# A change to a kernel

A Trainium2 kernel in raw Bass. Each change is traced through the code before it is run; then its result is given, and at the end why.

## The inputs

The reference program's inputs, by name, type and shape:

~~~text
x: float32 [4, 256, 256]
cond_2048: float32 [4, 256]
L0_cond_rms_weight: float32 [256]
L0_cond_Wk: float32 [256, 256]
L0_cond_Wo: float32 [256, 256]
L0_cond_ln_gamma: float32 [256]
L0_cond_ln_beta: float32 [256]
L0_ffn_Wr: float32 [256, 8]
L0_ffn_We: float32 [8, 256, 256]
L0_ffn_be: float32 [8, 256]
~~~

## The kernel

This version passes the check below. Lines that stand in the diff are not repeated here, as marked.

~~~python
from contextlib import ExitStack
import concourse.bass as bass
from concourse import mybir
P = 128
F32 = mybir.dt.float32
F32R = mybir.dt.float32r
U32 = mybir.dt.uint32
ALU = mybir.AluOpType
ACT = mybir.ActivationFunctionType
AX_X = mybir.AxisListType.X
def adaln_ffn_kernel(
    nc: bass.Bass,
    x: bass.AP,
    cond: bass.AP,
    rms_weight: bass.AP,
    Wk: bass.AP,
    Wo: bass.AP,
    ln_gamma: bass.AP,
    ln_beta: bass.AP,
    Wr: bass.AP,
    We: bass.AP,
    be: bass.AP,
    out: bass.AP,
):
    B, S, H = x.shape
    E, _, F = We.shape
    N_BLOCKS = 8
    LAYER = 1
    EPS = 1e-6
    T = B * S // P
    C = H // P
    NB = B * N_BLOCKS
    PB = P // NB
    BP = P // B
# ... lines 35 to 40 stand in the diff
    halves = "(c p) -> c p"
    ctx = ExitStack()
    with ctx:
        def sb(name, shape, dt=F32):
            return ctx.enter_context(nc.sbuf_tensor(name, shape, dt))
        def sem(name):
            return ctx.enter_context(nc.semaphore(name))
        x_sb = sb("x_sb", [P, T, H])
        x1 = sb("x1", [P, T, H])
        out_sb = sb("out_sb", [P, T, F])
        wk_sb = sb("wk_sb", [P, C, H])
        wo_sb = sb("wo_sb", [P, C, H])
        wkT = sb("wkT", [P, C, H])
        woT = sb("woT", [P, C, H])
# ... lines 55 to 63 stand in the diff
        score_max = sb("score_max", [P, B])
        score_c = sb("score_c", [P, NB])
        prob = sb("prob", [P, NB])
        prob_sum = sb("prob_sum", [P, B])
        prob_rec = sb("prob_rec", [P, B])
        weighted = sb("weighted", [P, C, NB])
        attended = sb("attended", [P, C, B])
        att_bc = sb("att_bc", [P, C, P])
        ident = sb("ident", [P, P])
        ones = sb("ones", [P, P])
        blk_sel = sb("blk_sel", [P, NB])
        iota_e = sb("iota_e", [P, E])
# ... lines 76 to 82 stand in the diff
        y_b = sb("y_b", [P, T])
        y_c = sb("y_c", [P, T])
        rstd = sb("rstd", [P, T])
        z = sb("z", [P, 2, H])
        h32 = sb("h32", [P, 2, C, P])
        h_hi = sb("h_hi", [P, 2, C, P], F32R)
        h_lo = sb("h_lo", [P, 2, C, P], F32R)
        we_sb = sb("we_sb", [P, E, C, F])
        we_hi = sb("we_hi", [P, E, C, F], F32R)
        we_lo = sb("we_lo", [P, E, C, F], F32R)
# ... lines 93 to 99 stand in the diff
        is_2nd = sb("is_2nd", [P, 2, E])
        e_2nd = sb("e_2nd", [P, 2, 1])
        e_den = sb("e_den", [P, 2, 1])
# ... lines 103 to 128 stand in the diff
        wr_ready, we_hi_ready, we_lo_ready = sem("wr_ready"), sem("we_hi_ready"), sem("we_lo_ready")
        z_ready, zT_ready, h_ready = sem("z_ready"), sem("zT_ready"), sem("h_ready")
# ... lines 131 to 136 stand in the diff
        bank_free = [sem(f"bank_free{n}") for n in range(BANKS)]
        out_ready, stored = sem("out_ready"), sem("stored")
        block = ctx.enter_context(nc.Block())
        def half(vector, row):
            return vec_rows[C * row:C * (row + 1), :], vector.rearrange(halves, p=P)
        @block.sync
# ... lines 143 to 152 stand in the diff
            sp.wait_ge(stored, 16 * PAIRS)
        @block.gpsimd
# ... lines 155 to 160 stand in the diff
            nc.gpsimd.affine_select(out=ident[:], in_=ones[:], compare_op=ALU.is_equal, fill=0.0, base=0,
                                    pattern=[[-1, P]], channel_multiplier=1)
            nc.gpsimd.affine_select(out=blk_sel[:], in_=ones[:, 0:NB], compare_op=ALU.is_ge, fill=0.0, base=0,
                                    pattern=[[-PB, NB]], channel_multiplier=1).then_inc(pool_done, 1)
# ... lines 165 to 225 stand in the diff
                if not isinstance(u, int) or u >= 2:
                    act.wait_ge(lo_ready, u - 1)
                for c in range(C):
                    last = nc.scalar.activation(h32[:, s, c], ps_zT[:, c * P:(c + 1) * P], ACT.Identity,
                                                bias=vec[:, C + c:C + c + 1], scale=vec[:, c:c + 1])
                last.then_inc(h_ready, 1)
            def second_gate(u, s):
                act.wait_ge(top_ready, u + 1)
                nc.scalar.activation(e_2nd[:, s], top_v[:, s, 0:1], ACT.Exp, bias=top_v[:, s, 1:2],
# ... lines 235 to 241 stand in the diff
                    e = EB * n + j
                    last = nc.scalar.activation(stage[:, s, k + j], ring[n][:, j * F:(j + 1) * F], ACT.Copy,
                                                scale=gates[:, s, e:e + 1])
                last.then_inc(bank_free[n], 1)
# ... lines 246 to 268 stand in the diff
            with act.Fori(1, PAIRS - 1) as i:
                step(2 * i, 0, False)
                step(2 * i + 1, 1, False)
            step(T - 2, 0, False)
            step(T - 1, 1, True)
        @block.vector
        def _(dve):
            links = [0]
            def link(ins):
# ... lines 278 to 298 stand in the diff
                                    score_max[:].unsqueeze(2).to_broadcast([P, B, N_BLOCKS]),
                                    ALU.subtract).then_inc(score_ready, 1)
            dve.wait_ge(prob_ready, 1)
            nc.vector.tensor_reduce(prob_sum[:], prob[:].rearrange(by_seq, b=B), AX_X, ALU.add).then_inc(dve_done, 1)
            link(nc.vector.tensor_tensor(weighted[:], blkT[:], prob[:].unsqueeze(1).to_broadcast([P, C, NB]),
                                         ALU.mult))
            links[0] += 1
            dve.wait_ge(dve_done, links[0])
            nc.vector.reciprocal(prob_rec[:], prob_sum[:]).then_inc(dve_done, 1)
            links[0] += 1
            link(nc.vector.tensor_reduce(attended[:], weighted[:].rearrange("p c (b n) -> p c b n", b=B), AX_X, ALU.add))
            nc.vector.tensor_tensor(att_bc[:].rearrange("p c (b r) -> p c b r", b=B),
# ... lines 311 to 332 stand in the diff
                if not isinstance(u, int) or u >= 2:
                    dve.wait_ge(zT_ready, u - 1)
                nc.vector.tensor_scalar(z[:, s], x1[:, u], mv[:, u, 0:1], rstd[:, bass.ds(u, 1)],
# ... lines 336 to 341 stand in the diff
                dve.wait_ge(hi_ready, u + 1)
                nc.vector.tensor_sub(h_lo[:, s], h32[:, s], h_hi[:, s].bitcast(F32)).then_inc(lo_ready, 1)
# ... lines 344 to 353 stand in the diff
                                        ALU.is_equal).then_inc(dve_done, 1)
            def gate(u, s, done):
                dve.wait_ge(e_ready, u + 1)
                dve.wait_ge(dve_done, done + 2)
                nc.vector.tensor_scalar(e_den[:, s], e_2nd[:, s], 1.0, None, ALU.add).then_inc(dve_done, 1)
                nc.vector.scalar_tensor_tensor(out=e_both[:, s], in0=is_2nd[:, s], scalar=e_2nd[:, s], in1=is_1st[:, s],
                                               op0=ALU.mult, op1=ALU.add)
                dve.wait_ge(dve_done, done + 3)
# ... lines 362 to 367 stand in the diff
                    e = EB * n + j
                    before = x_sb[:, t] if e == 0 else acc[:, s]
                    ins = nc.vector.scalar_tensor_tensor(out=acc[:, s], in0=ring[n][:, j * F:(j + 1) * F],
                                                         scalar=gates[:, s, e:e + 1], in1=before,
                                                         op0=ALU.mult, op1=ALU.add)
                    if j < EB - 1:
                        ins.then_inc(dve_done, 1)
# ... lines 375 to 409 stand in the diff
                if not last:
                    top_two(t + 1, 1 - s, done + 2)
                    gate(t + 1, 1 - s, done + 2)
            STEP = SUMS + PREP
            step(0, 0, base, False)
            step(1, 1, base + STEP, False)
            with dve.Fori(1, PAIRS - 1) as i:
                step(2 * i, 0, base + STEP * (2 * i), False)
                step(2 * i + 1, 1, base + STEP * (2 * i + 1), False)
            step(T - 2, 0, base + STEP * (T - 2), False)
# ... lines 420 to 467 stand in the diff
                last = nc.tensor.matmul(ps_proj[:, 0:H], att_bc[:, c], woT[:, c], start=(c == 0), stop=(c == C - 1))
            last.then_inc(proj_ready, 1)
# ... lines 470 to 518 stand in the diff
                step(2 * i, 0, False)
                step(2 * i + 1, 1, False)
            step(T - 2, 0, False)
            step(T - 1, 1, True)
_INS = ['x', 'cond_2048', 'L0_cond_rms_weight', 'L0_cond_Wk', 'L0_cond_Wo', 'L0_cond_ln_gamma', 'L0_cond_ln_beta',
        'L0_ffn_Wr', 'L0_ffn_We', 'L0_ffn_be']
_OUTS = [((4, 256, 256), 'float32')]
def kernel(**inputs):
    import numpy as _np
    import concourse.bacc as _bacc
    from concourse import mybir as _mybir
    from concourse.bass_utils import run_bass_kernel_spmd as _run
    nc = _bacc.Bacc("TRN2", target_bir_lowering=False, num_devices=1)
    arrays, args = {}, []
    for name in _INS:
        a = _np.ascontiguousarray(inputs[name])
        arrays[f"in_{name}_dram"] = a
        args.append(nc.dram_tensor(f"in_{name}_dram", a.shape, _mybir.dt.from_np(a.dtype), kind="ExternalInput").ap())
    for i, (shape, dtype) in enumerate(_OUTS):
        dt = _mybir.dt.from_np(_np.dtype(dtype))
        args.append(nc.dram_tensor(f"out_{i}_dram", shape, dt, kind="ExternalOutput").ap())
    adaln_ffn_kernel(nc, *args)
    r = _run(nc, [arrays], core_ids=[0])
    got = tuple(r.results[0][f"out_{i}_dram"] for i in range(len(_OUTS)))
    return got[0]
~~~

## The check

Each version is built for the chip and then run in the instruction-level simulator with its race detector on. The run must end, and the outputs must be finite and agree with the reference within bounds. A version can fail by a data race, a semaphore race, a deadlock, NaN or inf, wrong values, a read of memory that it has not written, or a refusal by the build. The simulator fills memory that was never written with NaN and refuses most reads of bytes that still belong to an earlier tile. The race detector takes semaphore waits and drains, with what follows from them, as order. Queue order serves between TensorE's matmuls and transposes, except in the row-tile case below; on another engine it does not order a compute instruction's write after an earlier compute instruction's read, whatever the distance. It also counts as data races, when nothing orders them, two engines on one PSUM bank and 32-partition quadrant, reads included; two matmuls from different row tiles of one tiling mode into one bank and quadrant; and two Pool instructions in which different Q7 cores both read or both write the same 16 partitions, the cores being counted from each operand's start partition. A wait on an engine's compute instruction covers its earlier compute instructions. Most reads of SBUF or PSUM bytes last written under another tensor's name are refused, padding included.

## Change 1, to the kernel above

~~~diff
--- before.py
+++ after.py
@@ -35,6 +35,7 @@
     BANKS = E * F // 512
     EB = E // BANKS
     PAIRS = T // 2
+    Q = 32
     assert C == 2 and F == 256 and BANKS == 4 and EB == 2 and T == 8
     x_v = x.rearrange("b s h -> (b s) h").rearrange("(p t) h -> p t h", t=T)
     out_v = out.rearrange("b s h -> (b s) h").rearrange("(p t) h -> p t h", t=T)
@@ -55,9 +56,12 @@
         vec_rows = sb("vec_rows", [4 * C, P])
         vec = sb("vec", [P, 4 * C])
         kq = sb("kq", [P, C])
-        u_bc = sb("u_bc", [P, C, P])
+        u_sb = sb("u_sb", [P, C])
+        x_pair = sb("x_pair", [P, 2, 2, H])
+        x_sum = sb("x_sum", [P, H])
         blkT = sb("blkT", [P, C, NB])
-        key_sq = sb("key_sq", [P, C, NB])
+        to_sum = sb("to_sum", [P, C, 2, NB])
+        proj_sb = sb("proj_sb", [P, H])
         k_ln = sb("k_ln", [P, NB])
         k_rstd = sb("k_rstd", [P, NB])
         score = sb("score", [P, NB])
@@ -76,7 +80,6 @@
         eps = sb("eps", [P, 1])
         stats = sb("stats", [P, T, 6])
         mv = sb("mv", [P, T, 2])
-        var_e = sb("var_e", [P, T])
         v_ln = sb("v_ln", [P, T])
         y0 = sb("y0", [P, T])
         y_a = sb("y_a", [P, T])
@@ -93,7 +96,8 @@
         wr_sb = sb("wr_sb", [P, C, E])
         wr_hi = sb("wr_hi", [P, C, E], F32R)
         wr_lo = sb("wr_lo", [P, C, E], F32R)
-        be_sb = sb("be_sb", [E, F])
+        be_sb = sb("be_sb", [3 * Q, F])
+        be_3 = sb("be_3", [3 * Q, F], F32R)
         top_v = sb("top_v", [P, 2, 8])
         top_i = sb("top_i", [P, 2, 8], U32)
         is_1st = sb("is_1st", [P, 2, E])
@@ -103,26 +107,29 @@
         e_rec = sb("e_rec", [P, 2, 1])
         e_both = sb("e_both", [P, 2, E])
         gates = sb("gates", [P, 2, E])
-        gatesT = sb("gatesT", [E, 2, P])
+        gates_3 = sb("gates_3", [P, 2, 3 * Q])
+        gatesT = sb("gatesT", [3 * Q, 2, P], F32R)
         acc = sb("acc", [P, 2, F])
         stage = sb("stage", [P, 2, 5, F])
         part = sb("part", [P, 2, 4, F])
         bank = [ctx.enter_context(nc.psum_tensor(f"bank{n}", [P, 512], F32)) for n in range(8)]
         ring = bank[0:BANKS]
-        ps_zT, ps_bias, ps_small = bank[4], bank[5], bank[6]
-        ps_proj = bank[7]
+        ps_zT, ps_bias, ps_small, ps_proj = bank[4], bank[5], bank[6], bank[7]
+        LOGITS, GATES_T = slice(0, E), slice(P, 2 * P)
         x_in = [sem(f"x_in{i}") for i in range(PAIRS)]
         wk_in, wo_in, vec_in, wr_in, be_in = sem("wk_in"), sem("wo_in"), sem("vec_in"), sem("wr_in"), sem("be_in")
-        we_in = [sem(f"we_in{n}") for n in range(BANKS)]
+        we_in = [sem(f"we_in{e}") for e in range(E)]
         const_ready = sem("const_ready")
         pool_done, dve_done, act_done = sem("pool_done"), sem("dve_done"), sem("act_done")
         vecT_ready, vec_ready = sem("vecT_ready"), sem("vec_ready")
         wkT_raw, wkT_ready = sem("wkT_raw"), sem("wkT_ready")
         woT_raw, woT_ready = sem("woT_raw"), sem("woT_ready")
         kq_ready, u_raw, u_ready = sem("kq_ready"), sem("u_raw"), sem("u_ready")
-        blk_raw, blk0_ready, blk1_ready = sem("blk_raw"), sem("blk0_ready"), sem("blk1_ready")
-        keys_ready, dots_ready, key_sq_ready, key_ss_ready = (
-            sem("keys_ready"), sem("dots_ready"), sem("key_sq_ready"), sem("key_ss_ready"))
+        x_sum_ready, blk_raw, blk_ready = sem("x_sum_ready"), sem("blk_raw"), sem("blk_ready")
+        keys_ready, key_sq_ready, ub_ready, key_sums_ready = (
+            sem("keys_ready"), sem("key_sq_ready"), sem("ub_ready"), sem("key_sums_ready"))
+        proj_copied, x1_ready = sem("proj_copied"), sem("x1_ready")
+        h0_ready, zeros_ready, be_ready = sem("h0_ready"), sem("zeros_ready"), sem("be_ready")
         k_rstd_ready, score_ready, prob_ready = sem("k_rstd_ready"), sem("score_ready"), sem("prob_ready")
         att_ready, proj_ready = sem("att_ready"), sem("proj_ready")
         var_ready, y0_ready = sem("var_ready"), sem("y0_ready")
@@ -131,6 +138,7 @@
         hi_ready, lo_ready = sem("hi_ready"), sem("lo_ready")
         logits_ready, top_ready, e_ready, gates_ready = (
             sem("logits_ready"), sem("top_ready"), sem("e_ready"), sem("gates_ready"))
+        parts_ready = sem("parts_ready")
         gatesT_raw, gatesT_ready = sem("gatesT_raw"), sem("gatesT_ready")
         bias_ready, bias_staged = sem("bias_ready"), sem("bias_staged")
         bank_ready = [sem(f"bank_ready{n}") for n in range(BANKS)]
@@ -143,10 +151,9 @@
         def _(sp):
             for i in range(PAIRS):
                 sp.dma_start(x_sb[:, 2 * i:2 * i + 2, :], x_v[:, 2 * i:2 * i + 2, :]).then_inc(x_in[i], 16)
-            sp.dma_start(wo_sb[:], Wo.rearrange("(c p) h -> p c h", p=P)).then_inc(wo_in, 16)
             for n in range(BANKS):
                 for e in range(EB * n, EB * (n + 1)):
-                    sp.dma_start(we_sb[:, e], We[e].rearrange("(c p) f -> p c f", p=P)).then_inc(we_in[n], 16)
+                    sp.dma_start(we_sb[:, e], We[e].rearrange("(c p) f -> p c f", p=P)).then_inc(we_in[e], 16)
             with sp.Fori(0, PAIRS) as i:
                 sp.wait_ge(out_ready, 2 * i + 2)
                 sp.dma_start(out_v[:, bass.ds(2 * i, 2), :], out_sb[:, bass.ds(2 * i, 2), :]).then_inc(stored, 16)
@@ -155,6 +162,8 @@
         def _(pool):
             nc.gpsimd.memset(ones[:], 1.0).then_inc(pool_done, 1)
             nc.gpsimd.memset(eps[:], EPS)
+            nc.gpsimd.memset(be_sb[:], 0.0)
+            nc.gpsimd.memset(gates_3[:], 0.0).then_inc(zeros_ready, 1)
             nc.gpsimd.iota(iota_e[:], pattern=[[1, E]], base=0, channel_multiplier=0,
                            allow_small_or_imprecise_dtypes=True)
             pool.wait_ge(pool_done, 1)
@@ -165,61 +174,64 @@
             pool.wait_ge(pool_done, 2)
             nc.gpsimd.affine_select(out=blk_sel[:], in_=blk_sel[:], compare_op=ALU.is_ge, fill=0.0, base=PB - 1,
                                     pattern=[[PB, NB]], channel_multiplier=-1).then_inc(const_ready, 1)
-            for n in range(BANKS):
-                pool.wait_ge(we_hi_ready, n + 1)
-                es = slice(EB * n, EB * (n + 1))
-                nc.gpsimd.tensor_sub(we_lo[:, es], we_sb[:, es], we_hi[:, es].bitcast(F32)).then_inc(we_lo_ready, 1)
+            for row, vector in enumerate((ln_gamma, ln_beta, rms_weight, cond[LAYER])):
+                pool.dma_start(*half(vector, row)).then_inc(vec_in, 16)
+            pool.wait_ge(zeros_ready, 1)
+            for q in range(3):
+                pool.dma_start(be_sb[q * Q:q * Q + E, :], be).then_inc(be_in, 16)
+            pool.dma_start(wr_sb[:], Wr.rearrange("(c p) e -> p c e", p=P)).then_inc(wr_in, 16)
+            for e in range(E):
+                pool.wait_ge(we_hi_ready, e + 1)
+                nc.gpsimd.tensor_sub(we_lo[:, e], we_sb[:, e], we_hi[:, e].bitcast(F32)).then_inc(we_lo_ready, 1)
+            pool.wait_ge(proj_copied, 1)
+            for t in range(2, T):
+                nc.gpsimd.tensor_add(x1[:, t], x_sb[:, t], proj_sb[:]).then_inc(x1_ready, 1)
+            SUMS = 4
             def sum_up(t, s, done):
                 pool.wait_ge(bank_free[1], t + 1)
                 nc.gpsimd.tensor_add(part[:, s, 0], stage[:, s, 0], stage[:, s, 1]).then_inc(pool_done, 1)
+                pool.wait_ge(bank_free[2], t + 1)
+                pool.wait_ge(pool_done, done + 1)
+                nc.gpsimd.tensor_add(part[:, s, 1], acc[:, s], part[:, s, 0]).then_inc(pool_done, 1)
                 pool.wait_ge(bias_staged, t + 1)
-                pool.wait_ge(pool_done, done + 1)
-                nc.gpsimd.tensor_add(part[:, s, 1], stage[:, s, 2], part[:, s, 0]).then_inc(pool_done, 1)
-                pool.wait_ge(bank_free[2], t + 1)
                 pool.wait_ge(pool_done, done + 2)
-                nc.gpsimd.tensor_add(part[:, s, 2], acc[:, s], part[:, s, 1]).then_inc(pool_done, 1)
+                nc.gpsimd.tensor_add(part[:, s, 2], stage[:, s, 2], part[:, s, 1]).then_inc(pool_done, 1)
                 pool.wait_ge(bank_free[3], t + 1)
                 pool.wait_ge(pool_done, done + 3)
                 nc.gpsimd.tensor_add(part[:, s, 3], stage[:, s, 3], part[:, s, 2]).then_inc(pool_done, 1)
                 pool.wait_ge(pool_done, done + 4)
                 nc.gpsimd.tensor_add(out_sb[:, t, :], stage[:, s, 4], part[:, s, 3]).then_inc(out_ready, 1)
-            SUMS = 4
             with pool.Fori(0, PAIRS) as i:
                 sum_up(2 * i, 0, 2 + SUMS * (2 * i))
                 sum_up(2 * i + 1, 1, 2 + SUMS * (2 * i + 1))
         @block.scalar
         def _(act):
             act.dma_start(wk_sb[:], Wk.rearrange("(c p) h -> p c h", p=P)).then_inc(wk_in, 16)
-            for row, vector in enumerate((ln_gamma, ln_beta, rms_weight, cond[LAYER])):
-                act.dma_start(*half(vector, row)).then_inc(vec_in, 16)
-            act.dma_start(wr_sb[:], Wr.rearrange("(c p) e -> p c e", p=P)).then_inc(wr_in, 16)
-            act.dma_start(be_sb[:], be).then_inc(be_in, 16)
+            act.dma_start(wo_sb[:], Wo.rearrange("(c p) h -> p c h", p=P)).then_inc(wo_in, 16)
             nc.scalar.preload_act_table_set("natural_log_exp_and_others")
+            def high_weights(e):
+                act.wait_ge(we_in[e], 16)
+                nc.scalar.copy(we_hi[:, e], we_sb[:, e]).then_inc(we_hi_ready, 1)
             act.wait_ge(wkT_raw, 1)
             nc.scalar.activation(wkT[:].rearrange("p c h -> p (c h)"), bank[0][:], ACT.Identity).then_inc(wkT_ready, 1)
-            act.wait_ge(blk_raw, 1)
-            nc.scalar.activation(blkT[:, 1], bank[4][:, 0:NB], ACT.Identity).then_inc(blk1_ready, 1)
+            act.wait_ge(woT_raw, 1)
+            nc.scalar.activation(woT[:].rearrange("p c h -> p (c h)"), bank[1][:], ACT.Identity).then_inc(woT_ready, 1)
             act.wait_ge(keys_ready, 1)
-            nc.scalar.activation(key_sq[:], bank[5][:, 0:C * NB].rearrange("p (c n) -> p c n", c=C),
+            nc.scalar.activation(to_sum[:, :, 0], bank[5][:, 0:C * NB].rearrange("p (c n) -> p c n", c=C),
                                  ACT.Square).then_inc(key_sq_ready, 1)
-            act.wait_ge(key_ss_ready, 1)
-            nc.scalar.activation(k_ln[:], bank[7][:, 0:NB], ACT.Ln, bias=eps[:], scale=1.0 / H).then_inc(act_done, 1)
+            act.wait_ge(key_sums_ready, 1)
+            nc.scalar.activation(k_ln[:], bank[6][:, 0:NB], ACT.Ln, bias=eps[:], scale=1.0 / H).then_inc(act_done, 1)
             act.wait_ge(act_done, 1)
             nc.scalar.activation(k_rstd[:], k_ln[:], ACT.Exp, scale=-0.5).then_inc(k_rstd_ready, 1)
-            act.wait_ge(woT_raw, 1)
-            nc.scalar.activation(woT[:].rearrange("p c h -> p (c h)"), bank[1][:], ACT.Identity).then_inc(woT_ready, 1)
+            high_weights(0)
             act.wait_ge(score_ready, 1)
             nc.scalar.activation(prob[:], score_c[:], ACT.Exp).then_inc(prob_ready, 1)
-            def high_weights(n):
-                act.wait_ge(we_in[n], 16 * EB)
-                es = slice(EB * n, EB * (n + 1))
-                nc.scalar.copy(we_hi[:, es], we_sb[:, es]).then_inc(we_hi_ready, 1)
-            high_weights(0)
-            high_weights(1)
-            def rstd_start(k, done, t0, t1):
+            for e in range(1, 5):
+                high_weights(e)
+            def rstd_start(k, t0, t1):
                 act.wait_ge(var_ready, k)
                 nc.scalar.activation(v_ln[:, t0:t1], mv[:, t0:t1, 1], ACT.Ln, bias=eps[:]).then_inc(act_done, 1)
-                act.wait_ge(act_done, done)
+                act.wait_ge(act_done, k + 1)
                 nc.scalar.activation(y0[:, t0:t1], v_ln[:, t0:t1], ACT.Exp, scale=-0.5).then_inc(y0_ready, 1)
             def scale_shift(u, s):
                 act.wait_ge(zT_ready, u + 1)
@@ -235,7 +247,7 @@
                                      scale=-1.0).then_inc(e_ready, 1)
             def copy_gatesT(t, s):
                 act.wait_ge(gatesT_raw, t + 1)
-                nc.scalar.activation(gatesT[:, s], ps_small[0:E, 128:128 + P], ACT.Identity).then_inc(gatesT_ready, 1)
+                nc.scalar.activation(gatesT[:, s], ps_small[0:3 * Q, GATES_T], ACT.Identity).then_inc(gatesT_ready, 1)
             def gated(t, s, n, k):
                 act.wait_ge(bank_ready[n], t + 1)
                 for j in range(EB):
@@ -246,23 +258,30 @@
             def stage_bias(t, s):
                 act.wait_ge(bias_ready, t + 1)
                 nc.scalar.activation(stage[:, s, 2], ps_bias[:, 0:F], ACT.Identity).then_inc(bias_staged, 1)
-            rstd_start(1, 2, 0, 2)
+            rstd_start(1, 0, 1)
+            act.wait_ge(proj_ready, 1)
+            nc.scalar.activation(proj_sb[:], ps_proj[:, 0:H], ACT.Identity).then_inc(proj_copied, 1)
             act.wait_ge(vec_ready, 1)
-            scale_shift(0, 0)
-            high_weights(2)
-            high_weights(3)
-            second_gate(0, 0)
-            rstd_start(2, 3, 2, T)
+            act.wait_ge(zT_ready, 1)
+            nc.scalar.activation(h32[:, 0, 0], ps_zT[:, 0:P], ACT.Identity, bias=vec[:, C:C + 1],
+                                 scale=vec[:, 0:1]).then_inc(h_ready, 1)
+            rstd_start(2, 1, 2)
+            for e in range(5, E):
+                high_weights(e)
             def step(t, s, last):
-                copy_gatesT(t, s)
                 if not last:
                     scale_shift(t + 1, 1 - s)
+                if isinstance(t, int) and t == 0:
+                    second_gate(0, 0)
+                copy_gatesT(t, s)
                 if not isinstance(t, int) or t >= 2:
                     act.wait_ge(out_ready, t - 1)
                 gated(t, s, 1, 0)
-                stage_bias(t, s)
+                if isinstance(t, int) and t == 0:
+                    rstd_start(3, 2, T)
                 if not last:
                     second_gate(t + 1, 1 - s)
+                stage_bias(t, s)
                 gated(t, s, 3, 3)
             step(0, 0, False)
             step(1, 1, False)
@@ -278,21 +297,35 @@
                 links[0] += 1
                 ins.then_inc(dve_done, 1)
                 dve.wait_ge(dve_done, links[0])
+            dve.wait_ge(x_in[0], 16)
+            dve.wait_ge(x_in[1], 16)
+            link(nc.vector.tensor_add(x_pair[:, 0], x_sb[:, 0:2], x_sb[:, 2:4]))
             dve.wait_ge(vecT_ready, 1)
             nc.vector.tensor_copy(vec[:], bank[2][:, 0:4 * C]).then_inc(vec_ready, 1)
             dve.wait_ge(vec_ready, 1)
             nc.vector.tensor_tensor(kq[:], vec[:, 2 * C:3 * C], vec[:, 3 * C:4 * C], ALU.mult).then_inc(kq_ready, 1)
+            dve.wait_ge(x_in[2], 16)
+            link(nc.vector.tensor_add(x_pair[:, 1], x_pair[:, 0], x_sb[:, 4:6]))
+            dve.wait_ge(x_in[3], 16)
+            link(nc.vector.tensor_add(x_pair[:, 0], x_pair[:, 1], x_sb[:, 6:8]))
+            nc.vector.tensor_add(x_sum[:], x_pair[:, 0, 0], x_pair[:, 0, 1]).then_inc(x_sum_ready, 1)
             dve.wait_ge(u_raw, 1)
+            nc.vector.tensor_copy(u_sb[:], bank[3][:, 0:C]).then_inc(u_ready, 1)
+            dve.wait_ge(u_ready, 1)
+            dve.wait_ge(blk_raw, 1)
+            nc.vector.tensor_copy(blkT[:].rearrange("p c n -> p (c n)"), bank[4][:, 0:C * NB]).then_inc(blk_ready, 1)
+            dve.wait_ge(blk_ready, 1)
             for c in range(C):
-                last = nc.vector.tensor_scalar(u_bc[:, c], ones[:], bank[3][:, c:c + 1], None, ALU.mult)
-            last.then_inc(u_ready, 1)
+                last = nc.vector.tensor_scalar(to_sum[:, c, 1], blkT[:, c], u_sb[:, c:c + 1], None, ALU.mult)
+            last.then_inc(ub_ready, 1)
             dve.wait_ge(wr_in, 16)
-            link(nc.vector.tensor_copy(wr_hi[:], wr_sb[:]))
+            dve.wait_ge(be_in, 16 * 3)
+            nc.vector.tensor_copy(wr_hi[:], wr_sb[:])
+            link(nc.vector.tensor_copy(be_3[:], be_sb[:]))
             nc.vector.tensor_sub(wr_lo[:], wr_sb[:], wr_hi[:].bitcast(F32)).then_inc(wr_ready, 1)
-            dve.wait_ge(blk_raw, 1)
-            nc.vector.tensor_copy(blkT[:, 0], bank[3][:, 0:NB]).then_inc(blk0_ready, 1)
+            nc.vector.tensor_sub(be_3[Q:2 * Q], be_sb[Q:2 * Q], be_3[Q:2 * Q].bitcast(F32)).then_inc(be_ready, 1)
             dve.wait_ge(k_rstd_ready, 1)
-            link(nc.vector.tensor_tensor(score[:], bank[6][:, 0:NB], k_rstd[:], ALU.mult))
+            link(nc.vector.tensor_tensor(score[:], bank[6][:, NB:2 * NB], k_rstd[:], ALU.mult))
             by_seq = "p (b n) -> p b n"
             link(nc.vector.tensor_reduce(score_max[:], score[:].rearrange(by_seq, b=B), AX_X, ALU.max))
             nc.vector.tensor_tensor(score_c[:].rearrange(by_seq, b=B), score[:].rearrange(by_seq, b=B),
@@ -311,22 +344,20 @@
                                     attended[:].unsqueeze(3).to_broadcast([P, C, B, BP]),
                                     prob_rec[:].unsqueeze(1).unsqueeze(3).to_broadcast([P, C, B, BP]),
                                     ALU.mult).then_inc(att_ready, 1)
-            def tile_stats(i):
-                ts = slice(2 * i, 2 * i + 2)
-                link(nc.vector.tensor_tensor(x1[:, ts, :], x_sb[:, ts, :],
-                                             ps_proj[:, 0:H].unsqueeze(1).to_broadcast([P, 2, H]), ALU.add))
-                for t in (2 * i, 2 * i + 1):
+            def token_stats(tiles):
+                for t in tiles:
                     last = nc.vector.bn_stats(stats[:, t], x1[:, t])
                 link(last)
-                for t in (2 * i, 2 * i + 1):
+                for t in tiles:
                     last = nc.vector.bn_aggr(mv[:, t], stats[:, t])
-                return last
+                last.then_inc(var_ready, 1)
             def refine(k, t0, t1):
                 ts = slice(t0, t1)
-                link(nc.vector.tensor_scalar(var_e[:, ts], mv[:, ts, 1], EPS, None, ALU.add))
+                dve.wait_ge(var_ready, k)
                 dve.wait_ge(y0_ready, k)
                 link(nc.vector.tensor_tensor(y_a[:, ts], y0[:, ts], y0[:, ts], ALU.mult))
-                link(nc.vector.tensor_tensor(y_b[:, ts], y_a[:, ts], var_e[:, ts], ALU.mult))
+                link(nc.vector.scalar_tensor_tensor(out=y_b[:, ts], in0=mv[:, ts, 1], scalar=EPS, in1=y_a[:, ts],
+                                                    op0=ALU.add, op1=ALU.mult))
                 link(nc.vector.tensor_scalar(y_c[:, ts], y_b[:, ts], -0.5, 1.5, ALU.mult, ALU.add))
                 link(nc.vector.tensor_tensor(rstd[:, ts], y0[:, ts], y_c[:, ts], ALU.mult))
             def normalise(u, s):
@@ -336,6 +367,8 @@
                                         ALU.subtract, ALU.mult).then_inc(z_ready, 1)
             def split(u, s):
                 dve.wait_ge(h_ready, u + 1)
+                if isinstance(u, int) and u == 0:
+                    dve.wait_ge(h0_ready, 1)
                 if not isinstance(u, int) or u >= 2:
                     dve.wait_ge(bank_ready[BANKS - 1], u - 1)
                 nc.vector.tensor_copy(h_hi[:, s], h32[:, s]).then_inc(hi_ready, 1)
@@ -344,10 +377,10 @@
             def top_two(u, s, done):
                 dve.wait_ge(const_ready, 1)
                 dve.wait_ge(logits_ready, u + 1)
-                nc.vector.max(top_v[:, s], ps_small[:, 0:E]).then_inc(top_ready, 1)
+                nc.vector.max(top_v[:, s], ps_small[:, LOGITS]).then_inc(top_ready, 1)
                 dve.wait_ge(const_ready, 1)
                 dve.wait_ge(top_ready, u + 1)
-                nc.vector.max_index(top_i[:, s], top_v[:, s], ps_small[:, 0:E]).then_inc(dve_done, 1)
+                nc.vector.max_index(top_i[:, s], top_v[:, s], ps_small[:, LOGITS]).then_inc(dve_done, 1)
                 dve.wait_ge(dve_done, done + 1)
                 nc.vector.tensor_scalar(is_1st[:, s], iota_e[:], top_i[:, s, 0:1], None, ALU.is_equal)
                 nc.vector.tensor_scalar(is_2nd[:, s], iota_e[:], top_i[:, s, 1:2], None,
@@ -362,6 +395,11 @@
                 nc.vector.reciprocal(e_rec[:, s], e_den[:, s]).then_inc(dve_done, 1)
                 dve.wait_ge(dve_done, done + 4)
                 nc.vector.tensor_scalar(gates[:, s], e_both[:, s], e_rec[:, s], None, ALU.mult).then_inc(gates_ready, 1)
+                dve.wait_ge(gates_ready, u + 1)
+                high = gates_3[:, s, 0:2 * Q].rearrange("p (q e) -> p q e", q=2)[:, :, 0:E]
+                nc.vector.tensor_copy(high.bitcast(F32R), gates[:, s].unsqueeze(1).to_broadcast([P, 2, E])).then_inc(dve_done, 1)
+                dve.wait_ge(dve_done, done + 5)
+                nc.vector.tensor_sub(gates_3[:, s, 2 * Q:2 * Q + E], gates[:, s], gates_3[:, s, 0:E]).then_inc(parts_ready, 1)
             def add_gated(t, s, n, done):
                 dve.wait_ge(bank_ready[n], t + 1)
                 for j in range(EB):
@@ -375,35 +413,39 @@
                         dve.wait_ge(dve_done, done + 1)
                     else:
                         ins.then_inc(bank_free[n], 1)
-            PREP = 4
+            PREP = 5
             SUMS = 2
             dve.wait_ge(proj_ready, 1)
-            tile_stats(0).then_inc(var_ready, 1)
-            dve.wait_ge(var_ready, 1)
-            refine(1, 0, 2)
+            link(nc.vector.tensor_add(x1[:, 0], x_sb[:, 0], ps_proj[:, 0:H]))
+            token_stats([0])
+            link(nc.vector.tensor_add(x1[:, 1], x_sb[:, 1], proj_sb[:]))
+            refine(1, 0, 1)
             normalise(0, 0)
-            for i in range(1, PAIRS):
-                last = tile_stats(i)
-                if i < PAIRS - 1:
-                    link(last)
-                if i == 1:
-                    split(0, 0)
-            last.then_inc(var_ready, 1)
+            token_stats([1])
+            dve.wait_ge(zT_ready, 1)
+            nc.vector.tensor_scalar(h32[:, 0, 1], bank[5][:, 0:P], vec[:, 1:2], vec[:, C + 1:C + 2], ALU.mult,
+                                    ALU.add).then_inc(h0_ready, 1)
+            split(0, 0)
+            refine(2, 1, 2)
+            normalise(1, 1)
             base = links[0]
             top_two(0, 0, base)
             gate(0, 0, base)
             links[0] += PREP
-            dve.wait_ge(var_ready, 2)
-            refine(2, 2, T)
+            split(1, 1)
+            dve.wait_ge(x1_ready, T - 2)
+            token_stats(range(2, T))
+            refine(3, 2, T)
             base = links[0]
             def step(t, s, done, last):
-                if not last:
+                first = isinstance(t, int) and t == 0
+                if not last and not first:
                     normalise(t + 1, 1 - s)
                 dve.wait_ge(gates_ready, t + 1)
                 if not isinstance(t, int) or t >= 2:
                     dve.wait_ge(out_ready, t - 1)
                 add_gated(t, s, 0, done)
-                if not last:
+                if not last and not first:
                     split(t + 1, 1 - s)
                 dve.wait_ge(bank_free[0], t + 1)
                 add_gated(t, s, 2, done + 1)
@@ -420,48 +462,43 @@
             step(T - 1, 1, base + STEP * (T - 1), True)
         @block.tensor
         def _(pe):
-            pe.wait_ge(const_ready, 1)
-            pe.wait_ge(vec_in, 16 * 4)
-            nc.tensor.transpose(bank[2][:, 0:4 * C], vec_rows[:], ident[0:4 * C, 0:4 * C]).then_inc(vecT_ready, 1)
             def transpose_weights(dst, w):
                 for c in range(C):
                     for k in range(C):
                         last = nc.tensor.transpose(dst[:, c * H + k * P:c * H + (k + 1) * P],
                                                    w[:, k, c * P:(c + 1) * P], ident[:])
                 return last
+            pe.wait_ge(const_ready, 1)
             pe.wait_ge(wk_in, 16)
             transpose_weights(bank[0], wk_sb).then_inc(wkT_raw, 1)
+            pe.wait_ge(vec_in, 16 * 4)
+            nc.tensor.transpose(bank[2][:, 0:4 * C], vec_rows[:], ident[0:4 * C, 0:4 * C]).then_inc(vecT_ready, 1)
+            pe.wait_ge(wo_in, 16)
+            transpose_weights(bank[1], wo_sb).then_inc(woT_raw, 1)
             pe.wait_ge(kq_ready, 1)
             for c in range(C):
                 for k in range(C):
                     last = nc.tensor.matmul(bank[3][:, c:c + 1], wk_sb[:, k, c * P:(c + 1) * P], kq[:, k:k + 1],
                                             start=(k == 0), stop=(k == C - 1))
             last.then_inc(u_raw, 1)
-            pe.wait_ge(u_ready, 1)
-            for t in range(T):
-                if t % 2 == 0:
-                    pe.wait_ge(x_in[t // 2], 16)
-                for c in range(C):
-                    last = nc.tensor.matmul(bank[3 + c][:, 0:NB], x_sb[:, t, c * P:(c + 1) * P], blk_sel[:],
-                                            start=(t == 0), stop=(t == T - 1))
+            pe.wait_ge(x_sum_ready, 1)
+            for c in range(C):
+                last = nc.tensor.matmul(bank[4][:, c * NB:(c + 1) * NB], x_sum[:, c * P:(c + 1) * P], blk_sel[:],
+                                        start=True, stop=True)
             last.then_inc(blk_raw, 1)
-            pe.wait_ge(blk0_ready, 1)
-            pe.wait_ge(blk1_ready, 1)
+            pe.wait_ge(blk_ready, 1)
             pe.wait_ge(wkT_ready, 1)
             for k in range(C):
                 for c in range(C):
                     last = nc.tensor.matmul(bank[5][:, k * NB:(k + 1) * NB], wkT[:, c, k * P:(k + 1) * P], blkT[:, c],
                                             start=(c == 0), stop=(c == C - 1))
             last.then_inc(keys_ready, 1)
-            for c in range(C):
-                last = nc.tensor.matmul(bank[6][:, 0:NB], u_bc[:, c], blkT[:, c], start=(c == 0), stop=(c == C - 1))
-            last.then_inc(dots_ready, 1)
+            pe.wait_ge(ub_ready, 1)
             pe.wait_ge(key_sq_ready, 1)
             for c in range(C):
-                last = nc.tensor.matmul(bank[7][:, 0:NB], ones[:], key_sq[:, c], start=(c == 0), stop=(c == C - 1))
-            last.then_inc(key_ss_ready, 1)
-            pe.wait_ge(wo_in, 16)
-            transpose_weights(bank[1], wo_sb).then_inc(woT_raw, 1)
+                last = nc.tensor.matmul(bank[6][:, 0:2 * NB], ones[:], to_sum[:, c].rearrange("p a n -> p (a n)"),
+                                        start=(c == 0), stop=(c == C - 1))
+            last.then_inc(key_sums_ready, 1)
             pe.wait_ge(woT_ready, 1)
             pe.wait_ge(att_ready, 1)
             for c in range(C):
@@ -470,49 +507,56 @@
             def transpose_tile(u, s):
                 pe.wait_ge(z_ready, u + 1)
                 for c in range(C):
-                    last = nc.tensor.transpose(ps_zT[:, c * P:(c + 1) * P], z[:, s, c * P:(c + 1) * P], ident[:])
+                    dst = bank[5][:, 0:P] if c and isinstance(u, int) and u == 0 else ps_zT[:, c * P:(c + 1) * P]
+                    last = nc.tensor.transpose(dst, z[:, s, c * P:(c + 1) * P], ident[:])
                 last.then_inc(zT_ready, 1)
-            def route(u, s):
-                pe.wait_ge(lo_ready, u + 1)
-                terms = [(h, w, c) for c in range(C) for h, w in
-                         ((h_hi, wr_hi), (h_hi, wr_lo), (h_lo, wr_hi), (h_lo, wr_lo))]
-                for k, (h, w, c) in enumerate(terms):
-                    last = nc.tensor.matmul(ps_small[:, 0:E], h[:, s, c], w[:, c],
-                                            start=(k == 0), stop=(k == len(terms) - 1))
-                last.then_inc(logits_ready, 1)
-            def experts(t, s, n):
-                if not isinstance(t, int) or t >= 1:
-                    pe.wait_ge(bank_free[n], t)
-                if isinstance(t, int) and t == 0:
-                    pe.wait_ge(we_lo_ready, n + 1)
-                terms = [(h, w, c) for c in range(C) for h, w in ((h_hi, we_hi), (h_hi, we_lo), (h_lo, we_hi))]
-                for k, (h, w, c) in enumerate(terms):
-                    last = nc.tensor.matmul(ring[n][:], h[:, s, c], w[:, EB * n:EB * (n + 1), c],
-                                            start=(k == 0), stop=(k == len(terms) - 1))
-                last.then_inc(bank_ready[n], 1)
+            TERMS = 3 * C
+            def route(u, s, k):
+                c = k // 3
+                h, w = ((h_hi, wr_hi), (h_hi, wr_lo), (h_lo, wr_hi))[k % 3]
+                if k == 0:
+                    pe.wait_ge(lo_ready, u + 1)
+                    if not isinstance(u, int) or u >= 1:
+                        pe.wait_ge(gatesT_ready, u)
+                ins = nc.tensor.matmul(ps_small[:, LOGITS], h[:, s, c], w[:, c], start=(k == 0), stop=(k == TERMS - 1))
+                if k == TERMS - 1:
+                    ins.then_inc(logits_ready, 1)
             def transpose_gates(t, s):
-                pe.wait_ge(gates_ready, t + 1)
-                nc.tensor.transpose(ps_small[0:E, 128:128 + P], gates[:, s], ident[:]).then_inc(gatesT_raw, 1)
+                pe.wait_ge(parts_ready, t + 1)
+                nc.tensor.transpose(ps_small[0:3 * Q, GATES_T], gates_3[:, s], ident[:]).then_inc(gatesT_raw, 1)
             def bias(t, s):
                 pe.wait_ge(gatesT_ready, t + 1)
                 if not isinstance(t, int) or t >= 1:
                     pe.wait_ge(bias_staged, t)
-                nc.tensor.matmul(ps_bias[:, 0:F], gatesT[:, s], be_sb[:], start=True, stop=True).then_inc(bias_ready, 1)
+                else:
+                    pe.wait_ge(be_ready, 1)
+                nc.tensor.matmul(ps_bias[:, 0:F], gatesT[:, s], be_3[:], start=True, stop=True).then_inc(bias_ready, 1)
+            def experts(t, s, n, between=()):
+                if not isinstance(t, int) or t >= 1:
+                    pe.wait_ge(bank_free[n], t)
+                else:
+                    pe.wait_ge(we_lo_ready, EB * (n + 1))
+                terms = [(h, w, c) for c in range(C) for h, w in ((h_hi, we_hi), (h_hi, we_lo), (h_lo, we_hi))]
+                for k, (h, w, c) in enumerate(terms):
+                    ins = nc.tensor.matmul(ring[n][:], h[:, s, c], w[:, EB * n:EB * (n + 1), c],
+                                           start=(k == 0), stop=(k == TERMS - 1))
+                    if k == TERMS - 1:
+                        ins.then_inc(bank_ready[n], 1)
+                    for at, issue in between:
+                        if at == k:
+                            issue()
+            def routing(u, s):
+                return [(k, lambda k=k: route(u, s, k)) for k in range(TERMS)]
             def step(t, s, last):
-                experts(t, s, 0)
-                transpose_gates(t, s)
-                if not last:
-                    transpose_tile(t + 1, 1 - s)
-                experts(t, s, 1)
-                bias(t, s)
-                experts(t, s, 2)
-                if not last:
-                    route(t + 1, 1 - s)
-                experts(t, s, 3)
+                first = isinstance(t, int) and t == 0
+                after0 = [(TERMS - 1, lambda: transpose_tile(t + 1, 1 - s))] * (not last)
+                experts(t, s, 0, (routing(0, 0) if first else []) + after0)
+                experts(t, s, 1, [(TERMS - 2, lambda: transpose_gates(t, s))])
+                experts(t, s, 2, [] if last else routing(t + 1, 1 - s))
+                experts(t, s, 3, [(1, lambda: bias(t, s))])
             transpose_tile(0, 0)
             pe.wait_ge(wr_ready, 1)
-            route(0, 0)
-            pe.wait_ge(be_in, 16)
+            pe.wait_ge(lo_ready, 1)
             step(0, 0, False)
             step(1, 1, False)
             with pe.Fori(1, PAIRS - 1) as i:
~~~

### Trace

1. Hunks in order.
   - Sizes and buffers: `Q = 32`; new `u_sb`, `x_pair`, `x_sum`, `to_sum`, `proj_sb`; `u_bc`, `key_sq`, `var_e` go. `be_sb` becomes [96, F]; `be_3`, `gates_3` and `gatesT` hold three parts.
   - Semaphores: `we_in` per expert; new `x_sum_ready`, `blk_ready`, `ub_ready`, `key_sums_ready`, `proj_copied`, `x1_ready`, `h0_ready`, `zeros_ready`, `be_ready`, `parts_ready`.
   - SP: Wo leaves the queue. Pool: two memsets, the small DMAs, `we_lo` per expert, x1[2..7], and a new sum order.
   - ACT: loads Wo, copies `proj_sb`, runs three `rstd_start` calls, and has a new step order.
   - DVE: x sums, blkT, to_sum, be_3, x1[0] and x1[1], h32[:, 0, 1], gates_3; PREP 5.
   - PE: key sums in bank 6, tile 0's second half in bank 5, and routing, gate transpose and bias placed between expert matmuls.

2. x sums and keys. Each `x_pair` write is linked, so the rewrite of `x_pair[:, 0]` follows its reader. PE waits `x_sum_ready` and writes bank 4 columns 0:2NB. DVE copies these out and raises `blk_ready`. `to_sum[:, :, 0]` comes from ACT (`key_sq_ready`) and `to_sum[:, :, 1]` from DVE (`ub_ready`); PE waits both. In bank 6, ACT reads first, and DVE's read at `NB:2 * NB` waits `k_rstd_ready`. The two readers are ordered.

3. Bias parts. Pool zeroes `be_sb` before `zeros_ready`, and its DMAs wait on that. DVE waits 48 on `be_in`. be_3 rows 0:8 hold hi, 32:40 lo and 64:72 hi; gates_3 columns hold hi, hi and lo. The matmul therefore gives hi·hi + hi·lo + lo·hi, with zeros elsewhere. Both subtract inputs start at partition 32, one quadrant. The in-place input was written by the linked copy. Both matmul operands are F32R.

4. Do the two reads of `ps_proj` (bank 7) collide? DVE does `link(nc.vector.tensor_add(x1[:, 0], x_sb[:, 0], ps_proj[:, 0:H]))` and then `token_stats([0])`, which raises var_ready to 1. ACT runs `rstd_start(1, 0, 1)`, which waits `var_ready` >= 1, before its `ps_proj` copy. DVE's read is thus complete before ACT's begins, and bank 7 is clean.

5. That same order raises a question about `proj_sb`: what holds DVE's read until ACT has written it? ACT's sequence is:
   - wait var_ready 1, then Ln on `mv[:, 0:1, 1]`;
   - wait act_done 2, then Exp into y0 (y0_ready 1);
   - wait proj_ready 1, then `nc.scalar.activation(proj_sb[:], ps_proj[:, 0:H], ACT.Identity).then_inc(proj_copied, 1)`.

   DVE's sequence is:
   - wait proj_ready 1, linked x1[0], linked bn_stats for t = 0;
   - bn_aggr raising var_ready to 1;
   - `link(nc.vector.tensor_add(x1[:, 1], x_sb[:, 1], proj_sb[:]))`;
   - only then `refine(1, 0, 1)`, with waits var_ready 1 and y0_ready 1.

   `link` increments after the instruction and waits only on DVE's own `dve_done`. The only `wait_ge(proj_copied, 1)` is Pool's. `proj_ready` comes from PE's matmul and says nothing about ACT's copy. DVE's last waits on ACT-derived events (`prob_ready`, and `att_ready`'s chain) predate the copy. Even `y0_ready` 1 would come before the copy in ACT's order, and it is waited on after the read.

6. The lines around this read are all printed: `token_stats` and `refine` are whole, and so is the sequence from `dve.wait_ge(proj_ready, 1)` on. No hidden wait can lie there. The ACT write and the DVE read of [P, H] bytes are unordered. In time, DVE needs one bn_aggr after bn_stats, while ACT starts two activations only when that bn_aggr has finished. The read will therefore meet `proj_sb` before its first write. It would take the NaN fill, which would run through x1[1] into stats, rstd and z.

7. Pool's readers of `proj_sb`: `pool.wait_ge(proj_copied, 1)` comes before the loop over t = 2..7. Six increments match DVE's `x1_ready` wait of T - 2 = 6. Its x_sb reads follow DVE's input waits through the projection chain.

8. Tile 0. PE puts c = 1 in bank 5 and c = 0 in bank 4. ACT reads bank 4 and DVE bank 5, both after zT_ready 1. split(0, 0) waits h_ready 1, with DVE's half on h0_ready. PE waits lo_ready 1 before step 0, so overwriting bank 4 with tile 1 is ordered after ACT's read.

9. ps_small. route(t+1) waits gatesT_ready t+1, which follows ACT's read and, through parts_ready, DVE's logits reads. transpose_gates(t) falls in experts 1 at k = 4 and routing in experts 2 (experts 0 for t = 0), so no open logits group is cleared. The PSUM page of the Trainium skill says such a clear covers the whole bank on the written quadrants; here it meets only a finished, consumed group.

10. Deadlock at step 0. PE's routing(0, 0) needs lo_ready 1. transpose_tile(1) needs z_ready 2, which DVE gives before top_two(0). ACT's scale_shift(1) then leads to second_gate(0), gate(0), parts_ready 1, the gate transpose and bank_ready[1] = 1. ACT's `rstd_start(3, 2, T)` waits var_ready 3 from DVE, which needs Pool's six adds; these need we_hi_ready 8, raised before ACT's step 0. The wait closes. In steps 1, a middle one and the last, transpose_tile(t+1) follows normalise(t+1), and the last step skips both. act_done gives 2, 3, 4 against k + 1.

11. Slot reuse. gate(t+1) rewrites gates_3 slot 1-s after DVE waited bank_ready[2] >= t+1, a PE instruction later than transpose_gates(t-1). PREP 5 matches max_index, is_2nd, e_den, e_rec and the new copy, and `done + 5` agrees.

12. Weighing. Steps 5 and 6 leave a certain missing edge: DVE reads `proj_sb` with no wait on `proj_copied`. The race detector should report this ACT-write/DVE-read pair on every schedule. The same defect could instead surface as NaN or as a never-written read, if the simulator stops on the value first. The forecast is a data race on `proj_sb`.

Verdict before the run: it fails with a data race (chance of passing: 3 in 100).

### Result

The version read memory that it had not written, or went out of bounds.

~~~text
RuntimeError: Attempt to read data for sbuf tensor proj_sb (id: 21) accessed memory that's uninitialized
~~~

## Trying a fix

Step 5 of the trace found this fault. The uninitialized `proj_sb` (id: 21) is what DVE's x1[1] add reads before ACT's copy. The repair tried here makes DVE wait on `proj_copied` there; reading `ps_proj` again at that place could collide with ACT in bank 7.

~~~diff
--- before.py
+++ after.py
@@ -419,4 +419,5 @@
             link(nc.vector.tensor_add(x1[:, 0], x_sb[:, 0], ps_proj[:, 0:H]))
             token_stats([0])
+            dve.wait_ge(proj_copied, 1)
             link(nc.vector.tensor_add(x1[:, 1], x_sb[:, 1], proj_sb[:]))
             refine(1, 0, 1)
~~~

ACT raises `proj_copied` once, after waits on `var_ready` 1, `act_done` 2 and `proj_ready` 1. DVE has raised `var_ready` before the new wait, so no cycle forms, and Pool's wait for the same count is unaffected. No count or buffer changes. What remains is a fault hidden behind this early stop: a later race, or wrong values from dropping the lo-by-lo routing term. The printed orders examined show none. Chance of passing: 88 in 100.

The patched version passed the check.

The run bears out the missing wait and the forecast that nothing else lay hidden; the patched version was not run on a chip. The patch cures the fault, and Pool's own wait is untouched. It orders the x1[1] add after ACT's Ln and Exp, since the copy comes after both, and it holds `refine(1, 0, 1)`, which does not read `proj_sb`, behind the copy as well. The wait and the add could instead stand after `normalise(0, 0)`, ahead of `token_stats([1])`; that placement was not run.

## Why change 1 failed

The deciding rule is in the code and in the overview page of the Trainium skill: engines run in parallel and synchronise only through semaphores. `link` waits only on DVE's own `dve_done`. Before the change every x1 tile was formed from `ps_proj` directly, behind `dve.wait_ge(proj_ready, 1)`, so no second engine's copy had to be awaited.

A chip would be harmed: x1[1] could be formed from old SBUF contents (not run).

The trace in hindsight. Steps 5 and 6 reached the cause; step 12 chose the wrong class. It says "The race detector should report this ACT-write/DVE-read pair on every schedule" and puts the never-written read second. That assumed, unchecked, that a missing order is reported before the value is refused.

Step 6 already had what was needed: one bn_aggr on DVE's side, and two activations on ACT's that start only after it. `proj_sb` is new in this change and has no earlier writer. The read therefore executes before there is any write to pair it with, and the check lists a read of unwritten memory as its own failure.

Step 6 also says the read "would take the NaN fill, which would run through x1[1]"; the run stopped at the read itself.

Step 4's finding on bank 7 holds, and the patched version still rests on the `var_ready` edge that it names.

To carry over. When a change gives an engine a new SBUF copy made by another engine, look for a wait that orders the reader after the copy, on the copy's own semaphore or through a chain of others that follows the copy. If there is none and the copy is the tensor's first write, work out which side executes first: a read that comes first may be refused as uninitialized rather than reported as a race.
